# A change to a kernel

A Trainium2 kernel in Tile for eight cores. Each change is traced through the code before it is run; then its result is given, and at the end why.

## The inputs

From the reference program:

~~~python
kernel_name = 'mk_adaln_d1_jaxref_r8_2eb056'
~~~

The reference program's inputs, by name, type and shape, before any split over the cores:

~~~text
L0_attn_x: bfloat16 [2, 1024, 128]
L0_attn_W_dq: bfloat16 [128, 32]
L0_attn_W_uq: bfloat16 [32, 128]
L0_attn_W_dkv: bfloat16 [128, 32]
L0_attn_W_uk: bfloat16 [32, 128]
L0_attn_W_uv: bfloat16 [32, 128]
L0_attn_W_o: bfloat16 [128, 128]
L0_ffn_Wr1: bfloat16 [128, 32]
L0_ffn_br1: bfloat16 [32]
L0_ffn_Wr2: bfloat16 [32, 8]
L0_ffn_br2: bfloat16 [8]
L0_ffn_Ws1: bfloat16 [128, 512]
L0_ffn_bs1: bfloat16 [512]
L0_ffn_Ws2: bfloat16 [512, 128]
L0_ffn_bs2: bfloat16 [128]
L0_ffn_We1: bfloat16 [8, 128, 512]
L0_ffn_be1: bfloat16 [8, 512]
L0_ffn_We2: bfloat16 [8, 512, 128]
L0_ffn_be2: bfloat16 [8, 128]
L0_c: bfloat16 [2, 128]
L0_wmod: bfloat16 [128, 768]
~~~

## The kernel

This version passes the check below.

~~~python
import concourse.bass as bass
from concourse import mybir
import ml_dtypes
import numpy as np
F32 = mybir.dt.float32
BF16 = mybir.dt.bfloat16
ALU = mybir.AluOpType
ACTF = mybir.ActivationFunctionType
AX = mybir.AxisListType
ENG = mybir.EngineType
RG = [list(range(8))]
NEG = -1.0e30
S_LEN = 1024
NT = 8
NWARM = 0
T2 = 128
ORDER = [3, 7, 6, 5, 4, 2, 1, 0]
PIECES = [[3, 5, 6, 7], [0, 1, 2, 4]]
def runs(tiles):
    r = []
    for j, t in enumerate(tiles):
        if r and r[-1][1] + r[-1][2] == t:
            r[-1][2] += 1
        else:
            r.append([j, t, 1])
    return r
def input_shard_spec():
    cols = (None, ("core_b", "hbm"))
    return {
        "L0_attn_x": ("core_a", None, None),
        "L0_c": ("core_a", None),
        "L0_attn_W_uq": cols,
        "L0_attn_W_uk": cols,
        "L0_attn_W_uv": cols,
    }
def bc(ap, shape):
    return ap.to_broadcast(shape)
def kernel(tc, ins, outs):
    nc = tc.nc
    out = outs[0][:]
    ins = {k: v[:] for k, v in ins.items()}
    pe, act, dve, pool = nc.tensor, nc.scalar, nc.vector, nc.gpsimd
    import contextlib
    with contextlib.ExitStack() as ctx:
        ctx.enter_context(tc.manual_schedule(engines={ENG.Activation, ENG.PE, ENG.DVE, ENG.SP}))
        sb = ctx.enter_context(tc.sbuf_pool(name="sb", bufs=1))
        wk = ctx.enter_context(tc.sbuf_pool(name="wk", bufs=2))
        ps_mx = ctx.enter_context(tc.psum_pool(name="ps_mx", bufs=2))
        ps_ex = ctx.enter_context(tc.psum_pool(name="ps_ex", bufs=4))
        def bank(shape, dt, name):
            return ps_ex.tile(shape, dt, name=name, tag="ex")
        x = ins["L0_attn_x"]
        xs = sb.tile([128, NT, 128], BF16, name="xs")
        xr = x[0].rearrange("(t p) c -> p t c", p=128)
        crow = sb.tile([1, 128], BF16, name="crow")
        wmod = sb.tile([128, 6, 128], BF16, name="wmod")
        wmr = ins["L0_wmod"].rearrange("k (s d) -> k s d", s=6)
        wd = sb.tile([128, 64], BF16, name="wd")
        wu = sb.tile([32, 96], BF16, name="wu")
        nc.gpsimd.dma_start(out=wu[:, 0:32], in_=ins["L0_attn_W_uq"])
        nc.gpsimd.dma_start(out=wu[:, 32:64], in_=ins["L0_attn_W_uk"])
        nc.gpsimd.dma_start(out=wu[:, 64:96], in_=ins["L0_attn_W_uv"])
        nc.sync.dma_start(out=crow[:], in_=ins["L0_c"])
        nc.sync.dma_start(out=xs[:, 0:4, :], in_=xr[:, 0:4, :])
        nc.sync.dma_start(out=wmod[:, 0:2, :], in_=wmr[:, 0:2, :])
        nc.sync.dma_start(out=wd[:, 0:32], in_=ins["L0_attn_W_dq"])
        nc.sync.dma_start(out=wd[:, 32:64], in_=ins["L0_attn_W_dkv"])
        nc.sync.dma_start(out=xs[:, 4:8, :], in_=xr[:, 4:8, :])
        ftab = np.zeros((8, 128, 6), dtype=np.float32)
        for r in range(8):
            ftab[r, :, r // 4] = 1.0
            ftab[r, :, 2 + r % 4] = 1.0
        fd = nc.inline_tensor(ftab, name="c_flags")
        pid = nc.sync.partition_id()
        flags = sb.tile([128, 6], F32, name="flags")
        nc.sync.dma_start(out=flags[:], in_=fd[bass.ds(pid, 1), :, :].rearrange("o p f -> (o p) f"))
        eye = np.eye(128, dtype=np.float32)
        mq = np.where(np.tril(np.ones((128, 128))) > 0, 0.0, NEG).astype(np.float32)
        cd = nc.inline_tensor(np.concatenate([eye, mq, mq.T], axis=1).astype(ml_dtypes.bfloat16), name="c_masks")
        masks = sb.tile([128, 3, 128], BF16, name="masks")
        nc.scalar.dma_start(out=masks[:], in_=cd[:].rearrange("p (a b) -> p a b", a=3))
        identb = masks[:, 0, :]
        maskq = masks[:, 1, :]
        maskt = masks[:, 2, :]
        identf = sb.tile([128, 128], F32, name="identf")
        cent = sb.tile([128, 128], F32, name="cent")
        wz = sb.tile([128, 512], BF16, name="wz")
        dve.memset(wz[:], 0.0)
        dm = ps_mx.tile([128, 2, 512], F32, name="dm", tag="mx")
        qps = ps_mx.tile([128, 2, 512], F32, name="qps", tag="mx")
        def warm(n):
            for _ in range(n):
                pe.matmul(dm[:, 0, :], lhsT=wz[:, 0:128], rhs=wz[:], start=True, stop=True)
        warm(4)
        act.preload_act_table(ACTF.Exp)
        ones1 = sb.tile([1, 1], BF16, name="ones1")
        dve.memset(ones1[:], 1.0)
        mhalf = sb.tile([128, NT], F32, name="mhalf")
        pool.memset(mhalf[:], -0.5)
        econst = sb.tile([128, 8], F32, name="econst")
        pool.memset(econst[:], 2.718281828459045)
        Qc = sb.tile([128, NT, 4, 32], BF16, name="Qc")
        Kc = sb.tile([128, NT, 4, 32], BF16, name="Kc")
        Vt = sb.tile([128, NT, 4, 32], BF16, name="Vt")
        dve.memset(Qc[:, :, :, 24:32], 0.0)
        dve.memset(Kc[:, :, :, 25:32], 0.0)
        dve.memset(Kc[:, :, :, 24:25], 1.0)
        pool.memset(Vt[:, :, :, 9:32], 0.0)
        pool.memset(Vt[:, :, :, 8:9], 1.0)
        cps = bank([128, 512], F32, "cps")
        pe.matmul(cps[:, 0:1], lhsT=crow[:], rhs=ones1[:], start=True, stop=True)
        warm(2)
        th = sb.tile([128, 1], F32, name="th")
        act.activation(th[:], cps[:, 0:1], ACTF.Tanh, scale=0.5)
        scu = sb.tile([128, 1], F32, name="scu")
        dve.scalar_tensor_tensor(scu[:], th[:], 1.0, cps[:, 0:1], ALU.add, ALU.mult)
        sc = sb.tile([128, 1], F32, name="sc")
        dve.tensor_scalar(sc[:], scu[:], 0.5, None, ALU.mult)
        sch = sb.tile([128, 2], BF16, name="sch")
        dve.tensor_scalar(sch[:, 0:1], scu[:], 0.5, None, ALU.mult)
        dve.tensor_tensor(sch[:, 1:2], sc[:], sch[:, 0:1], ALU.subtract)
        xT = sb.tile([128, S_LEN], BF16, name="xT")
        qkv = sb.tile([128, NT, 96], F32, name="qkv")
        st = sb.tile([128, NT, 6], F32, name="st")
        rstd = [sb.tile([128, 4], F32, name=f"rstd{i}") for i in range(2)]
        dd = [sb.tile([128, 4], F32, name=f"dd{i}") for i in range(2)]
        d2 = [sb.tile([128, 4], F32, name=f"d2{i}") for i in range(2)]
        s2 = [sb.tile([128, 4], F32, name=f"s2{i}") for i in range(2)]
        ve = [sb.tile([128, 4], F32, name=f"ve{i}") for i in range(2)]
        KQT = sb.tile([128, 2, S_LEN], BF16, name="KQT")
        KT = KQT[:, 0, :]
        QT = KQT[:, 1, :]
        KTs = sb.tile([128, S_LEN], BF16, name="KTs")
        QTm = sb.tile([128, S_LEN], BF16, name="QTm")
        def stats(hf):
            hs = slice(4 * hf, 4 * hf + 4)
            for t in range(4 * hf, 4 * hf + 4):
                dve.bn_stats(st[:, t, :], xs[:, t, :])
            dve.tensor_tensor(dd[:, hs], st[:, hs, 1], st[:, hs, 4], ALU.subtract)
            dve.scalar_tensor_tensor(s2[:, hs], st[:, hs, 2], 128e-5, st[:, hs, 5], ALU.add, ALU.add)
            dve.scalar_tensor_tensor(d2[:, hs], dd[:, hs], 0.25, dd[:, hs], ALU.mult, ALU.mult)
            dve.scalar_tensor_tensor(ve[:, hs], s2[:, hs], 1.0 / 128, d2[:, hs], ALU.mult, ALU.add)
            pool.tensor_tensor(rstd[:, hs], ve[:, hs], mhalf[:, hs], ALU.pow)
        def stats_a(ts):
            for t in ts:
                dve.bn_stats(st[:, t, :], xs[:, t, :])
        def stats_b(hf):
            hs = slice(4 * hf, 4 * hf + 4)
            dve.tensor_tensor(dd[hf][:], st[:, hs, 1], st[:, hs, 4], ALU.subtract)
            dve.scalar_tensor_tensor(s2[hf][:], st[:, hs, 2], 128e-5, st[:, hs, 5], ALU.add, ALU.add)
            dve.scalar_tensor_tensor(d2[hf][:], dd[hf][:], 0.25, dd[hf][:], ALU.mult, ALU.mult)
            dve.scalar_tensor_tensor(ve[hf][:], s2[hf][:], 1.0 / 128, d2[hf][:], ALU.mult, ALU.add)
            pool.tensor_tensor(rstd[hf][:], ve[hf][:], mhalf[:, 0:4], ALU.pow)
        def xtrans(hf):
            cs = slice(512 * hf, 512 * hf + 512)
            xps = bank([128, 4, 128], BF16, "xps")
            for j in range(4):
                pe.transpose(xps[:, j, :], xs[:, 4 * hf + j, :], identb)
            act.copy(xT[:, cs], xps[:].rearrange("p a b -> p (a b)"))
        mps = bank([128, 512], F32, "mps")
        for i, seg in enumerate((1, 0)):
            pe.matmul(mps[:, i:i + 1], lhsT=wmod[:, seg, :], rhs=sch[:, 0:1], start=True, stop=False)
            pe.matmul(mps[:, i:i + 1], lhsT=wmod[:, seg, :], rhs=sch[:, 1:2], start=False, stop=True)
        ca1 = sb.tile([128, 1], F32, name="ca1")
        act.activation(ca1[:], mps[:, 0:1], ACTF.Copy, bias=1.0)
        sa1 = sb.tile([128, 1], F32, name="sa1")
        act.copy(sa1[:], mps[:, 1:2])
        dve.tensor_scalar(cent[:], identb, -1.0 / 128, None, ALU.add)
        stats_a(range(0, 4))
        stats_b(0)
        wps = bank([32, 256], BF16, "wps")
        pe.transpose(wps[:, 0:128], wd[:, 0:32], identb)
        pe.transpose(wps[:, 128:256], wd[:, 32:64], identb)
        wdt = sb.tile([32, 256], BF16, name="wdt")
        act.copy(wdt[:], wps[:])
        xtrans(0)
        weff_ps = bank([128, 512], F32, "weff_ps")
        pe.matmul(weff_ps[:, 0:32], lhsT=wdt[:, 0:128], rhs=wu[:, 0:32], start=True, stop=True)
        pe.matmul(weff_ps[:, 32:96], lhsT=wdt[:, 128:256], rhs=wu[:, 32:96], start=True, stop=True)
        wp = sb.tile([128, 96], F32, name="wp")
        dve.tensor_scalar(wp[:], weff_ps[:, 0:96], ca1[:], None, ALU.mult)
        weff = sb.tile([128, 96], F32, name="weff")
        w2ps = bank([128, 512], F32, "w2ps")
        pe.matmul(w2ps[:, 0:96], lhsT=cent[:], rhs=wp[:], start=True, stop=True)
        wh = sb.tile([128, 96], BF16, name="wh")
        wl = sb.tile([128, 96], BF16, name="wl")
        act.copy(wh[:], w2ps[:, 0:96])
        act.copy(weff[:], weff_ps[:, 0:96])
        stats_a(range(4, 6))
        dve.tensor_tensor(wl[:], w2ps[:, 0:96], wh[:], ALU.subtract)
        stats_a(range(6, 8))
        stats_b(1)
        xtrans(1)
        cst = sb.tile([128, 96], F32, name="cst")
        q4 = [qps[:, hf, :].rearrange("p (a b) -> p a b", a=4) for hf in range(2)]
        def qkv_mm(hf):
            for j in range(4):
                t = 4 * hf + j
                pe.matmul(q4[hf][:, j, 0:96], lhsT=xT[:, 128 * t:128 * t + 128], rhs=wh[:], start=True, stop=False)
                pe.matmul(q4[hf][:, j, 0:96], lhsT=xT[:, 128 * t:128 * t + 128], rhs=wl[:], start=False, stop=True)
        def qkv_ev(hf, c):
            hs = slice(4 * hf, 4 * hf + 4)
            w = c.stop - c.start
            dve.tensor_tensor(qkv[:, hs, c], q4[hf][:, :, c], bc(rstd[hf][:].unsqueeze(2), [128, 4, w]), ALU.mult)
        qf = [sb.tile([128, 4, 32], F32, name=f"qf{hf}") for hf in range(2)]
        def heads(ap):
            return ap.rearrange("p t (h d) -> p t h d", h=4)
        def split_kq(hf):
            hs = slice(4 * hf, 4 * hf + 4)
            kin = heads(qkv[:, hs, 32:64])
            qin = heads(qf[hf][:])
            qkv_ev(hf, CK)
            qkv_ev(hf, CQ)
            dve.tensor_copy(Kc[:, hs, :, 0:8], kin)
            act.copy(Kc[:, hs, :, 16:24], kin)
            dve.tensor_tensor(qf[hf][:], qkv[:, hs, 0:32], bc(cst[:, 0:32].unsqueeze(1), [128, 4, 32]), ALU.add)
            dve.tensor_tensor(Kc[:, hs, :, 8:16], kin, Kc[:, hs, :, 0:8], ALU.subtract)
            dve.tensor_copy(Qc[:, hs, :, 0:8], qin)
            act.copy(Qc[:, hs, :, 8:16], qin)
            dve.tensor_tensor(Qc[:, hs, :, 16:24], qin, Qc[:, hs, :, 0:8], ALU.subtract)
        def split_v(hf):
            hs = slice(4 * hf, 4 * hf + 4)
            qkv_ev(hf, CV)
            vf = sb.tile([128, 4, 32], F32, name=f"vf{hf}")
            pool.tensor_tensor(vf[:], qkv[:, hs, 64:96], bc(cst[:, 64:96].unsqueeze(1), [128, 4, 32]), ALU.add)
            pool.tensor_copy(Vt[:, hs, :, 0:8], heads(vf[:]))
        def ktrans(hf, i):
            cs = slice(512 * hf, 512 * hf + 512)
            src = (Kc, Qc)[i]
            tps = bank([128, 512], BF16, "ktps")
            for j in range(4):
                pe.transpose(tps[:, 128 * j:128 * j + 128],
                             src[:, 4 * hf + j, :, :].rearrange("p h d -> p (h d)"), identb)
            if i == 0:
                act.copy(KQT[:, i, cs], tps[:])
                for p in range(2):
                    nc.sync.dma_start(out=KTs[64 * p:64 * p + 64, cs], in_=KQT[64 - 64 * p:128 - 64 * p, 0, cs])
            else:
                dve.tensor_copy(KQT[:, i, cs], tps[:])
        CQ, CK, CV = slice(0, 32), slice(32, 64), slice(64, 96)
        qkv_mm(0)
        cops = bank([128, 512], F32, "cops")
        pe.matmul(cops[:, 0:96], lhsT=bc(sa1[:], [128, 128]), rhs=weff[:], start=True, stop=True)
        act.copy(cst[:], cops[:, 0:96])
        split_kq(0)
        qkv_mm(1)
        warm(3)
        ktrans(0, 0)
        ktrans(0, 1)
        dve.tensor_copy(identf[:], identb)
        w1 = sb.tile([128, 9, 512], BF16, name="w1")
        w2 = sb.tile([128, 9, 4, 128], BF16, name="w2")
        nc.sync.dma_start(out=wmod[:, 2:6, :], in_=wmr[:, 2:6, :])
        wo = sb.tile([128, 128], BF16, name="wo")
        nc.sync.dma_start(out=wo[:], in_=ins["L0_attn_W_o"])
        b1 = sb.tile([128, 128], BF16, name="b1")
        b2 = sb.tile([9, 128], BF16, name="b2")
        wr1 = sb.tile([128, 32], BF16, name="wr1")
        wr2 = sb.tile([33, 8], BF16, name="wr2")
        br1r = sb.tile([1, 32], BF16, name="br1r")
        FI = sb.tile([128, 6, 128], BF16, name="FI")
        for i in range(6):
            pool.tensor_scalar(FI[:, i, :], identb, flags[:, i:i + 1], None, ALU.mult)
        dve.memset(b1[64:96, :], 0.0)
        r1s = [sb.tile([33, T2], BF16, name=f"r1_{i}") for i in range(2)]
        Gs = [sb.tile([T2, 9], BF16, name=f"G_{i}") for i in range(2)]
        for i in range(2):
            pool.memset(r1s[i][32:33, :], 1.0)
            pool.memset(Gs[i][:, 8:9], 1.0)
        iota8 = sb.tile([128, 8], F32, name="iota8")
        pool.iota(iota8[:], pattern=[[1, 8]], base=0, channel_multiplier=0,
                  allow_small_or_imprecise_dtypes=True)
        sbT = sb.tile([128, 1], F32, name="sbT")
        cbT = sb.tile([128, 1], F32, name="cbT")
        gs = sb.tile([128, 2, 128], F32, name="gs")
        gab = sb.tile([128, 2, 128], F32, name="gab")
        wob = sb.tile([128, 128], BF16, name="wob")
        br1 = sb.tile([32, 1], F32, name="br1")
        gbt = gab[:, 1, :]
        def clampg(dst, src, nm, shape):
            hi = wk.tile(shape, F32, name="hi" + nm, tag="ghi")
            lo = wk.tile(shape, F32, name="lo" + nm, tag="glo")
            sg = wk.tile(shape, F32, name="sg" + nm, tag="gsg")
            pool.tensor_scalar(hi[:], src, 0.25, None, ALU.max)
            pool.tensor_scalar(lo[:], src, -0.25, None, ALU.min)
            pool.tensor_scalar(sg[:], src, 0.0, None, ALU.is_ge)
            pool.tensor_tensor(hi[:], hi[:], lo[:], ALU.subtract)
            pool.tensor_tensor(hi[:], hi[:], sg[:], ALU.mult)
            pool.tensor_tensor(dst, hi[:], lo[:], ALU.add)
        def mod():
            gaps = bank([128, 512], F32, "gaps")
            for i, seg in enumerate((2, 5)):
                o = slice(128 * i, 128 * i + 128)
                for k in range(2):
                    pe.matmul(gaps[:, o], lhsT=bc(sch[:, k:k + 1], [128, 128]), rhs=wmod[:, seg, :],
                              start=(k == 0), stop=(k == 1))
            for i, seg in enumerate((3, 4)):
                for k in range(2):
                    pe.matmul(gaps[:, 256 + i:257 + i], lhsT=wmod[:, seg, :], rhs=sch[:, k:k + 1],
                              start=(k == 0), stop=(k == 1))
            pe.matmul(gaps[0:32, 260:261], lhsT=br1r[:], rhs=ones1[:], start=True, stop=True)
            act.copy(gs[:].rearrange("p b c -> p (b c)"), gaps[:, 0:256])
            act.copy(sbT[:], gaps[:, 256:257])
            act.activation(cbT[:], gaps[:, 257:258], ACTF.Copy, bias=1.0)
            act.copy(br1[:], gaps[0:32, 260:261])
            clampg(gab[:], gs[:], "a", [128, 2, 128])
            pool.tensor_tensor(wob[:], gab[:, 0, :], wo[:], ALU.mult)
        pm = sb.tile([128, NT, 2, 4], F32, name="pm")
        def chunks(qt):
            n = 128 * (qt + 1)
            return [(0, n)] if n <= 512 else [(0, 512), (512, n)]
        class MUnit:
            def __init__(self, qt, p, a, b):
                self.qt, self.p, self.a, self.b = qt, p, a, b
                self.last = b == 128 * (qt + 1)
            def masks(self):
                self.mx = ps_mx.tile([128, 2, 512], F32, name="mx", tag="mx")
                if self.last:
                    for j in range(2):
                        pe.matmul(self.mx[:, j, self.b - 128 - self.a:self.b - self.a], lhsT=identb, rhs=maskq,
                                  start=True, stop=False, skip_group_check=True)
            def scores(self):
                qt, a, b, mx = self.qt, self.a, self.b, self.mx
                h0 = 2 * self.p
                for j in range(2):
                    hp = slice(32 * (h0 + j), 32 * (h0 + j) + 32)
                    pe.matmul(mx[:, j, 0:b - a], lhsT=QT[hp, 128 * qt:128 * qt + 128], rhs=KT[hp, a:b],
                              start=not self.last, stop=True, skip_group_check=True, tile_position=(32 * (h0 + j), 0))
                if a == 0 and self.last:
                    dve.tensor_reduce(Qc[:, qt, h0:h0 + 2, 24:25], mx[:, :, 0:b], AX.X, ALU.max, negate=True)
                else:
                    dve.tensor_reduce(pm[:, qt, a // 512, h0:h0 + 2], mx[:, :, 0:b - a], AX.X, ALU.max)
                    if a:
                        dve.tensor_reduce(Qc[:, qt, h0:h0 + 2, 24:25],
                                          pm[:, qt, :, h0:h0 + 2].rearrange("p s h -> p h s"), AX.X, ALU.max,
                                          negate=True)
        def fin(qt, p):
            q0 = 128 * qt
            rows = slice(64 - 64 * p, 128 - 64 * p)
            tps = bank([128, 512], F32, "ftps")
            pe.matmul(tps[rows, 0:128], lhsT=Qc[:, qt, 2 * p:2 * p + 2, :].rearrange("p h d -> p (h d)"), rhs=identb,
                      start=True, stop=True, tile_position=(0, 64 - 64 * p))
            act.copy(QTm[rows, q0:q0 + 128], tps[rows, 0:128])
        pts = {}
        class EUnit:
            def __init__(self, qt, p, a, b):
                self.qt, self.p, self.a, self.b = qt, p, a, b
                self.ks = list(range(a // 128, b // 128))
                self.last = b == 128 * (qt + 1)
            def masks(self):
                used = self.b - self.a
                self.exs = [bank([128, 512], F32, "ex") for _ in range(2)]
                if self.last:
                    for j in range(2):
                        pe.matmul(self.exs[j][:, used - 128:used], lhsT=identb, rhs=maskt, start=True,
                                  stop=False, skip_group_check=True)
            def scores(self):
                q0 = 128 * self.qt
                h0 = 2 * self.p
                for i, k in enumerate(self.ks):
                    for j in range(2):
                        g = (h0 + j + 2) % 4
                        hs_ = slice(32 * g, 32 * g + 32)
                        pe.matmul(self.exs[j][:, 128 * i:128 * i + 128], lhsT=KTs[hs_, 128 * k:128 * k + 128],
                                  rhs=QTm[hs_, q0:q0 + 128], start=(i == 0 and not self.last), stop=True,
                                  skip_group_check=True, tile_position=(32 * g, 0))
            def exps(self):
                used = self.b - self.a
                h0 = 2 * self.p
                for j in range(2):
                    pt = wk.tile([128, 512], BF16, name="pt", tag="pt", bufs=28)
                    act.activation(pt[:, 0:used], self.exs[j][:, 0:used], ACTF.Exp, scale=float(8 ** -0.5))
                    for i, k in enumerate(self.ks):
                        pts[self.qt, h0 + j, k] = pt[:, 128 * i:128 * i + 128]
        def piece_of(qt):
            for pi, tl in enumerate(PIECES):
                if qt in tl:
                    return pi, tl.index(qt)
        accs = {}
        snds = {}
        def pv(qt):
            accT = bank([128, 128], F32, "accT")
            for k in range(qt + 1):
                for h in range(4):
                    pe.matmul(accT[32 * h:32 * h + 32, :], lhsT=Vt[:, k, h, :], rhs=pts[qt, h, k],
                              start=(k == 0), stop=(k == qt), skip_group_check=True, tile_position=(0, 32 * h))
            accs[qt] = wk.tile([128, 128], F32, name="accs", tag="accs", bufs=3)
            act.copy(accs[qt][:], accT[:])
        def norm(qt):
            pi, j = piece_of(qt)
            if pi not in snds:
                snds[pi] = sb.tile([128, 8, 4, 8], BF16, name=f"snd{pi}")
            nrm = bank([128, 36], F32, "nrm")
            selr = identf[:].rearrange("p (h d) -> p h d", h=4)[:, :, 0:9]
            pe.matmul(nrm[:], lhsT=accs[qt][:], rhs=selr, start=True, stop=True)
            nv = nrm[:].rearrange("p (h d) -> p h d", h=4)
            rc = wk.tile([128, 4], F32, name="rc", tag="rc")
            dve.reciprocal(rc[:], nv[:, :, 8])
            dve.tensor_tensor(snds[pi][:, j:8:4, :, :], bc(nv[:, :, 0:8].unsqueeze(1), [128, 2, 4, 8]),
                              bc(rc[:].unsqueeze(1).unsqueeze(3), [128, 2, 4, 8]), ALU.mult)
        rcvs = {}
        def send(pi):
            rcv = sb.tile([128, 8, 32], BF16, name=f"rcv{pi}")
            with tc.collective(replica_groups=RG, shared_outs=[rcv[:]], sems=1) as cc:
                n = cc.remote_dma_broadcast_einops(rcv[:], snds[pi][:].rearrange("p s h d -> p s (h d)"),
                                                   remote_sem=cc.sems[0], rearrange="R p S f -> S p R f")
                cc.wait_inc(cc.sems[0], n, acquire=[rcv[:]])
            rcvs[pi] = rcv
        class Piece:
            pass
        def post_stages(pi):
            P = Piece()
            P.pi = pi
            def s0():
                atp = bank([128, T2], F32, "atp")
                for g in range(2):
                    pe.matmul(atp[:], lhsT=rcvs[pi][:, 4 * g:4 * g + 4, :].rearrange("p r f -> p (r f)"),
                              rhs=FI[:, g, :], start=(g == 0), stop=(g == 1))
                att_t = wk.tile([128, T2], BF16, name="att_t", tag="att_t")
                dve.tensor_copy(att_t[:], atp[:])
                P.att_t = att_t
            def s1():
                yps = bank([T2, 128], F32, "yps")
                for j, t in enumerate(PIECES[pi]):
                    pe.matmul(yps[:], lhsT=FI[:, 2 + j, :], rhs=xs[:, t, :], start=(j == 0), stop=False)
                pe.matmul(yps[:], lhsT=P.att_t[:], rhs=wob[:], start=False, stop=True)
                st2 = wk.tile([T2, 6], F32, name="st2", tag="st2")
                dve.bn_stats(st2[:], yps[:])
                mv = wk.tile([T2, 2], F32, name="mv", tag="mv")
                dve.bn_aggr(mv[:], st2[:])
                ve2 = wk.tile([T2, 1], F32, name="ve2", tag="ve2")
                dve.tensor_scalar(ve2[:], mv[:, 1:2], 1e-5, None, ALU.add)
                P.x1 = sb.tile([T2, 128], F32, name=f"x1_{pi}")
                act.copy(P.x1[:], yps[:])
                rs2 = wk.tile([T2, 1], F32, name="rs2", tag="rs2")
                pool.tensor_tensor(rs2[:], ve2[:], mhalf[0:T2, 0:1], ALU.pow)
                xn = wk.tile([T2, 128], F32, name="xn", tag="xn")
                dve.tensor_scalar(xn[:], P.x1[:], mv[:, 0:1], rs2[:], ALU.subtract, ALU.mult)
                P.xn = xn
            def s2():
                htp = bank([128, T2], F32, "htp")
                pe.transpose(htp[:], P.xn[:], identf[0:T2, 0:T2])
                P.hT = wk.tile([128, T2], BF16, name="hT", tag="hT")
                dve.tensor_scalar(P.hT[:], htp[:], cbT[:], sbT[:], ALU.mult, ALU.add)
            def r0():
                rps = bank([32, T2], F32, "rps")
                pe.matmul(rps[:], lhsT=wr1[:], rhs=P.hT[:], start=True, stop=True)
                dve.tensor_scalar(r1s[pi][0:32, :], rps[:], br1[:], 0.0, ALU.add, ALU.max)
            def r1_():
                lps = bank([T2, 8], F32, "lps")
                pe.matmul(lps[:], lhsT=r1s[pi][:], rhs=wr2[:], start=True, stop=True)
                g8 = wk.tile([T2, 8], F32, name="g8", tag="g8")
                i8 = wk.tile([T2, 8], mybir.dt.uint32, name="i8", tag="i8")
                lg = wk.tile([T2, 8], F32, name="lg", tag="lg")
                dve.tensor_copy(lg[:], lps[:])
                dve.max_with_indices(g8[:], i8[:], lg[:])
                nb = wk.tile([T2, 1], F32, name="nb", tag="nb")
                dve.tensor_scalar(nb[:], g8[:, 0:1], -0.5, None, ALU.mult)
                P.t8 = wk.tile([T2, 8], F32, name="t8", tag="t8")
                act.activation(P.t8[:], g8[:], ACTF.Tanh, bias=nb[:], scale=0.5)
                i8f = wk.tile([T2, 2], F32, name="i8f", tag="i8f")
                dve.tensor_copy(i8f[:], i8[:, 0:2])
                oh = wk.tile([T2, 2, 8], F32, name="oh", tag="oh")
                for k in range(2):
                    dve.tensor_scalar(oh[:, k, :], iota8[0:T2, :], i8f[:, k:k + 1], 0.5, ALU.is_equal, ALU.mult)
                P.op = wk.tile([T2, 8], F32, name="op", tag="op")
                P.om = wk.tile([T2, 8], F32, name="om", tag="om")
                dve.tensor_tensor(P.op[:], oh[:, 0, :], oh[:, 1, :], ALU.add)
                dve.tensor_tensor(P.om[:], oh[:, 1, :], oh[:, 0, :], ALU.subtract)
            def r2():
                den = wk.tile([T2, 8], F32, name="den", tag="den")
                dve.tensor_scalar(den[:], P.t8[:], -1.0, 1.0, ALU.mult, ALU.add)
                rden = wk.tile([T2, 8], F32, name="rden", tag="rden")
                dve.reciprocal(rden[:], den[:])
                ge = wk.tile([T2, 8], F32, name="ge", tag="ge")
                dve.scalar_tensor_tensor(ge[:], P.t8[:], 1.0, rden[:], ALU.add, ALU.mult)
                gz = wk.tile([T2, 1], F32, name="gz", tag="gz")
                dve.reduce_sum(gz[:], ge[:], AX.X)
                gr = wk.tile([T2, 1], F32, name="gr", tag="gr")
                dve.reciprocal(gr[:], gz[:])
                gd = wk.tile([T2, 1], F32, name="gd", tag="gd")
                dve.scalar_tensor_tensor(gd[:], ge[:, 1:2], ge[:, 0:1], gr[:], ALU.subtract, ALU.mult)
                P.tw = wk.tile([T2, 1], F32, name="tw", tag="tw")
                act.activation(P.tw[:], gd[:], ACTF.Tanh, scale=0.25)
            def r3():
                P.wgt = wk.tile([T2, 8], F32, name="wgt", tag="wgt")
                dve.scalar_tensor_tensor(P.wgt[:], P.om[:], P.tw[:], P.op[:], ALU.mult, ALU.add)
                dve.tensor_copy(Gs[pi][:, 0:8], P.wgt[:])
            def r4():
                gtp = bank([9, T2], BF16, "gtp")
                pe.transpose(gtp[:], Gs[pi][:], identb[0:T2, 0:T2])
                P.GT = wk.tile([9, T2], BF16, name="GT", tag="GT")
                dve.tensor_copy(P.GT[:], gtp[:])
            return P, [s0, s1, s2, r0, r1_, r2, r3, r4]
        order = [0, 1, 2, 3, 4, 5, 6, 7, 8]
        def ffn_stages(P):
            pairs = [order[g:g + 2] for g in range(0, 9, 2)]
            hold = {}
            def up(gi):
                es = pairs[gi]
                hps = ps_mx.tile([128, 2, 512], F32, name="hps", tag="mx")
                for i, e in enumerate(es):
                    g, r = (2, 64) if e == 8 else (i, 32 * i + 4 * e)
                    gp = slice(32 * g, 32 * g + 32)
                    pe.matmul(hps[:, i, :].rearrange("p (j t) -> p j t", j=4), lhsT=b1[gp, :],
                              rhs=bc(identb[gp, r:r + 4].unsqueeze(2), [32, 4, T2]), start=True, stop=False,
                              skip_group_check=True, tile_position=(32 * g, 0))
                for i, e in enumerate(es):
                    for j in range(4):
                        pe.matmul(hps[:, i, j * T2:j * T2 + T2], lhsT=w1[:, e, 128 * j:128 * j + 128], rhs=P.hT[:],
                                  start=False, stop=True, skip_group_check=True)
                a = wk.tile([128, 2, 512], BF16, name="aT", tag="aT", bufs=3)
                act.activation(a[:, 0:len(es), 0:4 * T2], hps[:, 0:len(es), 0:4 * T2], ACTF.Silu)
                hold[gi] = a
            def down(gi):
                es = pairs[gi]
                a = hold[gi]
                ops = bank([T2, 2, 128], F32, "ops")
                for i, e in enumerate(es):
                    for j in range(4):
                        pe.matmul(ops[:, i, :], lhsT=a[:, i, j * T2:j * T2 + T2], rhs=w2[:, e, j, :],
                                  start=(j == 0), stop=(j == 3 and e != 8))
                    if e == 8:
                        pe.matmul(ops[:, i, :], lhsT=P.GT[:], rhs=b2[:], start=False, stop=True)
                if gi == 0:
                    P.acc = sb.tile([T2, 128], F32, name=f"facc{P.pi}")
                for i, e in enumerate(es):
                    if e == 0:
                        dve.tensor_scalar(P.acc[:], ops[:, i, :], P.wgt[:, e:e + 1], None, ALU.mult)
                    elif e == 8:
                        P.osh = ops[:, i, :]
                    else:
                        dve.scalar_tensor_tensor(P.acc[:], ops[:, i, :], P.wgt[:, e:e + 1], P.acc[:], ALU.mult,
                                                 ALU.add)
            def pre():
                dve.tensor_tensor(P.acc[:], P.acc[:], gbt, ALU.mult)
                dve.tensor_tensor(P.acc[:], P.acc[:], P.x1[:], ALU.add)
            def done():
                pi = P.pi
                t = sb.tile([T2, 128], F32, name=f"osh{pi}")
                dve.tensor_tensor(t[:], P.osh, gbt, ALU.mult)
                o = sb.tile([T2, 128], BF16, name=f"o{pi}")
                dve.tensor_tensor(o[:], P.acc[:], t[:], ALU.add)
                og = sb.tile([T2, 8, 128], BF16, name=f"og{pi}")
                with tc.collective(replica_groups=RG, shared_outs=[og[:]], sems=1) as cc:
                    n = cc.remote_dma_broadcast_einops(og[:], o[:], remote_sem=cc.sems[0], repeat="R p f -> S p R f")
                    cc.wait_inc(cc.sems[0], n, acquire=[og[:]])
                for j, t0, n in runs(PIECES[pi]):
                    for b in range(2):
                        nc.sync.dma_start(out=out[b, 128 * t0:128 * t0 + 128 * n, :].rearrange("(r p) c -> p r c", p=128),
                                          in_=og[:, 4 * b + j:4 * b + j + n, :])
            seq = []
            for gi in range(5):
                seq.append(lambda gi=gi: up(gi))
                if gi:
                    seq.append(lambda gi=gi: down(gi - 1))
            seq.append(pre)
            seq.append(lambda: down(4))
            seq.append(done)
            return seq
        mlist = [MUnit(qt, p, a, b) for qt in ORDER for p in range(2) for a, b in chunks(qt)]
        ready, fins, todo = [], [], []
        left = {qt: 2 * len(chunks(qt)) for qt in ORDER}
        done_q = []
        def norm_q(qt):
            norm(qt)
            done_q.append(qt)
            for pi, tl in enumerate(PIECES):
                if qt in tl and all(t in done_q for t in tl):
                    send(pi)
        def slot(i, mu):
            if mu is None:
                while fins:
                    _, qt, p = fins.pop(0)
                    fin(qt, p)
                    ready.extend(EUnit(qt, p, a, b) for a, b in chunks(qt))
            eu = ready.pop(0) if ready else None
            if mu:
                mu.masks()
            if eu:
                eu.masks()
            if mu:
                mu.scores()
            if eu:
                eu.scores()
            while fins and fins[0][0] <= i - 2:
                _, qt, p = fins.pop(0)
                fin(qt, p)
                ready.extend(EUnit(qt, p, a, b) for a, b in chunks(qt))
            if mu and mu.last:
                fins.append((i, mu.qt, mu.p))
            if eu:
                eu.exps()
            due = [f for d, f in todo if d <= i]
            todo[:] = [(d, f) for d, f in todo if d > i]
            for f in due:
                f()
            if eu:
                qt = eu.qt
                left[qt] -= 1
                if left[qt] == 0:
                    todo.append((i + 1, lambda: pv(qt)))
                    todo.append((i + 2, lambda: norm_q(qt)))
        def load_weights():
            nc.sync.dma_start(out=b1[0:32, :], in_=ins["L0_ffn_be1"].rearrange("e (j i) -> (e j) i", i=128))
            nc.sync.dma_start(out=b1[32:64, :], in_=ins["L0_ffn_be1"].rearrange("e (j i) -> (e j) i", i=128))
            nc.sync.dma_start(out=b1[64:68, :], in_=ins["L0_ffn_bs1"].rearrange("(j i) -> j i", i=128))
            nc.sync.dma_start(out=b2[0:8, :], in_=ins["L0_ffn_be2"])
            nc.sync.dma_start(out=b2[8:9, :], in_=ins["L0_ffn_bs2"].unsqueeze(0))
            nc.sync.dma_start(out=wr1[:], in_=ins["L0_ffn_Wr1"])
            nc.sync.dma_start(out=wr2[0:32, :], in_=ins["L0_ffn_Wr2"])
            nc.sync.dma_start(out=wr2[32:33, :], in_=ins["L0_ffn_br2"].unsqueeze(0))
            nc.sync.dma_start(out=br1r[:], in_=ins["L0_ffn_br1"].unsqueeze(0))
            nc.sync.dma_start(out=w1[:, 8, :], in_=ins["L0_ffn_Ws1"])
            nc.sync.dma_start(out=w2[:, 8, :, :], in_=ins["L0_ffn_Ws2"].rearrange("(j p) c -> p j c", p=128))
            for e0 in (0, 4):
                nc.sync.dma_start(out=w1[:, e0:e0 + 4, :], in_=ins["L0_ffn_We1"][e0:e0 + 4].rearrange("e c i -> c e i"))
                for e in range(e0, e0 + 4):
                    nc.sync.dma_start(out=w2[:, e, :, :],
                                      in_=ins["L0_ffn_We2"][e].rearrange("(j p) c -> p j c", p=128))
        half1 = [lambda: (split_kq(1), split_v(0), split_v(1)),
                 lambda: (ktrans(1, 1), ktrans(1, 0))]
        for i, mu in enumerate(mlist):
            slot(i, mu)
            if i < 2:
                half1[i]()
            if i == 1:
                load_weights()
            if i == 12:
                mod()
        i = len(mlist)
        while ready or todo or fins:
            slot(i, None)
            i += 1
        PA, sA = post_stages(0)
        PB, sB = post_stages(1)
        for f in sA[:3]:
            f()
        fA = ffn_stages(PA)
        sA = sA[3:]
        for i, f in enumerate(fA):
            f()
            if i < 2:
                for g in sA[2 * i:2 * i + 2 + i]:
                    g()
            elif sB and i < len(fA) - 2:
                sB.pop(0)()
        for f in sB:
            f()
        for f in ffn_stages(PB):
            f()
~~~

## The check

Each version is built for the chip and then run in the instruction-level simulator with its race detector on. The run must end, and the outputs must be finite and agree with the reference within bounds. A version can fail by a data race, a semaphore race, a deadlock, NaN or inf, wrong values, a read of memory that it has not written, or a refusal by the build. The simulator fills memory that was never written with NaN and refuses most reads of bytes that still belong to an earlier tile. Tile gives a tile its slot at its first write; tiles of one tag take their slots in the order in which the code first writes them, while other ready work may be reordered; a deadlock over slots is found when the kernel is built.

## Change 1, to the kernel above

~~~diff
--- before.py
+++ after.py
@@ -132,15 +132,6 @@
         QT = KQT[:, 1, :]
         KTs = sb.tile([128, S_LEN], BF16, name="KTs")
         QTm = sb.tile([128, S_LEN], BF16, name="QTm")
-        def stats(hf):
-            hs = slice(4 * hf, 4 * hf + 4)
-            for t in range(4 * hf, 4 * hf + 4):
-                dve.bn_stats(st[:, t, :], xs[:, t, :])
-            dve.tensor_tensor(dd[:, hs], st[:, hs, 1], st[:, hs, 4], ALU.subtract)
-            dve.scalar_tensor_tensor(s2[:, hs], st[:, hs, 2], 128e-5, st[:, hs, 5], ALU.add, ALU.add)
-            dve.scalar_tensor_tensor(d2[:, hs], dd[:, hs], 0.25, dd[:, hs], ALU.mult, ALU.mult)
-            dve.scalar_tensor_tensor(ve[:, hs], s2[:, hs], 1.0 / 128, d2[:, hs], ALU.mult, ALU.add)
-            pool.tensor_tensor(rstd[:, hs], ve[:, hs], mhalf[:, hs], ALU.pow)
         def stats_a(ts):
             for t in ts:
                 dve.bn_stats(st[:, t, :], xs[:, t, :])
@@ -433,7 +424,7 @@
                 P.x1 = sb.tile([T2, 128], F32, name=f"x1_{pi}")
                 act.copy(P.x1[:], yps[:])
                 rs2 = wk.tile([T2, 1], F32, name="rs2", tag="rs2")
-                pool.tensor_tensor(rs2[:], ve2[:], mhalf[0:T2, 0:1], ALU.pow)
+                pool.tensor_scalar(rs2[:], ve2[:], -0.5, None, ALU.pow)
                 xn = wk.tile([T2, 128], F32, name="xn", tag="xn")
                 dve.tensor_scalar(xn[:], P.x1[:], mv[:, 0:1], rs2[:], ALU.subtract, ALU.mult)
                 P.xn = xn
~~~

### Trace

1. The diff has two hunks.
 - Hunk 1 deletes the local function `stats(hf)`. Its body names `st`, `xs`, `dd`, `s2`, `d2`, `ve`, `rstd` and `mhalf`.
 - Hunk 2, in `s1()` of `post_stages`, replaces `pool.tensor_tensor(rs2[:], ve2[:], mhalf[0:T2, 0:1], ALU.pow)` by `pool.tensor_scalar(rs2[:], ve2[:], -0.5, None, ALU.pow)`. It touches `rs2` and `ve2` (both [128, 1] F32 in `wk`, two slots each) and drops one read of `mhalf`. No PSUM bank, semaphore, tag or shape changes.

2. Hunk 1: is `stats` called anywhere? The startup calls are `stats_a(range(0, 4))`, `stats_b(0)`, `stats_a(range(4, 6))`, `stats_a(range(6, 8))` and `stats_b(1)`. In the tail, `post_stages` calls `dve.bn_stats` directly. No line calls `stats(`. The deleted body would also have indexed `dd[:, hs]` on a Python list, since `dd = [sb.tile(...) for i in range(2)]`, so a call would have failed while tracing. A function never called emits no instruction, wait or increment. Closed by those five call lines.

3. Hunk 2, operands. `rs2` is `wk.tile([T2, 1], F32)` with T2 = 128, so [128, 1] fp32. `ve2` is [128, 1] fp32 in `wk`, which is an SBUF pool. GpSimd may not touch PSUM; neither operand is there. The PSUM tile `yps` is read by `dve.bn_stats` and by `act.copy(P.x1[:], yps[:])`, not by the changed line.

4. Is the form legal on this engine? The argument order is out, in, scalar1, scalar2, op0. The kernel already issues `pool.tensor_scalar(hi[:], src, 0.25, None, ALU.max)` on fp32 SBUF with an immediate and None, and `pool.tensor_scalar(FI[:, i, :], identb, flags[:, i:i + 1], None, ALU.mult)`. So the instruction form on Pool is exercised here. `ALU.pow` on Pool is exercised as a `tensor_tensor` in `stats_b`: `pool.tensor_tensor(rstd[hf][:], ve[hf][:], mhalf[:, 0:4], ALU.pow)`. The combination, pow inside a Pool `tensor_scalar`, appears on no other line. The Trainium skill does not say which ALU ops a Pool `tensor_scalar` takes. Both halves are shown legal separately; the pair stays a small residual risk of a refusal by the build.

5. Is the operand order right for pow? With in0 = `ve2` and scalar -0.5, `tensor_scalar` computes in0 op scalar, as `dve.tensor_scalar(xn[:], P.x1[:], mv[:, 0:1], rs2[:], ALU.subtract, ALU.mult)` needs x1 minus mean. No reverse flag is passed. So the result is (var + 1e-5)^-0.5. A reversed order would give (-0.5)^ve2, which is NaN for fractional exponents, but the subtract line fixes the direction.

6. Values: `pool.memset(mhalf[:], -0.5)` filled the old exponent, and -0.5 is exact in fp32. The base is positive: the variance from `bn_aggr` plus `1e-5`. Exponent and base match the former ones, so `rs2` stays finite and equal in meaning.

7. Ordering around the new instruction. `ve2` is written by `dve.tensor_scalar(ve2[:], mv[:, 1:2], 1e-5, None, ALU.add)`, then read on Pool; the edge DVE to Pool comes from Tile's tracking of the tile. `rs2` goes from Pool to the DVE line for `xn`. Both edges existed with the same tiles. The lost edge is Pool reading `mhalf`, whose only writer is an early memset on the same engine. Does any wait depend on it? Nothing rewrites `mhalf`, a `bufs=1` tile in `sb` with its own name, so no release or reuse hangs on the dropped read.

8. Does `mhalf` remain used and allocated? `stats_b` still reads `mhalf[:, 0:4]`, so the memset stays live and `rstd` remains defined. Columns 4 to 7 go unread, harmlessly. SBUF size is unchanged.

9. Slots of tags `ve2` and `rs2`: bufs=2 and two pieces give first writes at PA's `s1` and PB's `s1`, two allocations in two slots. No third tile of either tag arises, so slot waits do not change. `manual_schedule` lists Activation, PE, DVE and SP; Pool is left out, so Pool work may be reordered. The instruction is still bound by `ve2` before it and by `xn` after it.

10. Weighing: hunk 1 removes dead code. Hunk 2 swaps a filled tensor for the same immediate. The riskiest new access is the Pool `tensor_scalar` with pow; its operand is written by the `ve2` line, and its form matches `clampg`'s lines with an op Pool already runs in `stats_b`. The only remaining doubt is an unseen builder rule about that pair. The forecast is a pass.

Verdict before the run: it passes the check (chance of passing: 95 in 100).

### Result

The version was refused by the build.

~~~text
AssertionError: tensor_scalar on nc.gpsimd: op0=pow and op1=bypass must each be one of bypass, add, subtract, mult, max, min, is_equal, is_gt, is_ge, is_le, is_lt, the Pool engine's TENSOR_SCALAR op set (neuron-cc: NCC_IXCG966 "Instruction engine check failed (Pool)"; a bit-vector op pair is a Vector-engine-only form there, NCC_IBIR766). not_equal and the bit-vector ops run on nc.vector.tensor_scalar; divide, pow, mod and abs_max on neither engine's tensor_scalar
~~~

## Why change 1 failed

Another version passed the same check. Against the failing version (the hunks that bear on the fault; 4 others are left out):

~~~diff
--- before.py
+++ after.py
@@ -424,9 +426,11 @@
                 P.x1 = sb.tile([T2, 128], F32, name=f"x1_{pi}")
                 act.copy(P.x1[:], yps[:])
                 rs2 = wk.tile([T2, 1], F32, name="rs2", tag="rs2")
-                pool.tensor_scalar(rs2[:], ve2[:], -0.5, None, ALU.pow)
+                pool.tensor_tensor(rs2[:], ve2[:], mhalf[0:T2, 0:1], ALU.pow)
                 xn = wk.tile([T2, 128], F32, name="xn", tag="xn")
-                dve.tensor_scalar(xn[:], P.x1[:], mv[:, 0:1], rs2[:], ALU.subtract, ALU.mult)
+                P.xg = sb.tile([T2, 128], F32, name=f"xg_{pi}")
+                pool.tensor_tensor(P.xg[:], P.x1[:], rgb[:], ALU.mult)
+                dve.tensor_scalar(xn[:], yps[:], mv[:, 0:1], rs2[:], ALU.subtract, ALU.mult)
                 P.xn = xn
             def s2():
                 htp = bank([128, T2], F32, "htp")
~~~

The fault is the line `pool.tensor_scalar(rs2[:], ve2[:], -0.5, None, ALU.pow)` in `s1()`. It puts op0=pow, with no op1 given (the `None` is the second scalar), on the Pool engine's `tensor_scalar`. The build reads the pair as op0=pow and op1=bypass and raises an AssertionError. The deciding rule comes from the message: each op must be one of bypass, add, subtract, mult, max, min, is_equal, is_gt, is_ge, is_le, is_lt. Bypass is in that list and pow is not. The message adds that divide, pow, mod and abs_max run on neither engine's `tensor_scalar`, so moving the same line to `nc.vector` would not have helped.

Shapes, values and order play no part: `rs2` and `ve2` are [128, 1] fp32 tiles in SBUF, and the refusal is on the op alone. The deletion of `stats` is inert, because nothing calls it.

The cure is the printed hunk's `pool.tensor_tensor(rs2[:], ve2[:], mhalf[0:T2, 0:1], ALU.pow)`. It takes the exponent from the tile filled by `pool.memset(mhalf[:], -0.5)` and uses the `tensor_tensor` form, which `stats_b` also uses for pow. That removes the illegal instruction rather than hiding it. The hunk's other lines, on `xg` and `yps`, are not needed for this.

On a chip. The build refuses this version, so no program exists and nothing reaches a chip.

The trace in hindsight. Step 4 went wrong. It joined two facts, that the Pool `tensor_scalar` form is in use and that `ALU.pow` is in use on Pool in `tensor_tensor`, and took the pair to be nearly proved. Op support belongs to an instruction, so neither fact covers the other. The step did say that the pair stands on no other line, yet left it a "small residual risk", and step 10 forecast a pass on it.

The printed code gave a hint. Both passing pow lines read a filled tile for one constant, `mhalf`, where an immediate would be shorter; that detour likely marks a form the builder refuses. The Pool `tensor_scalar` calls printed use max, min, is_ge and mult, all on the message's list. That was a reason for doubt, not a proof: the list itself first appears in the message.

Steps 5 and 6 reason about the result of an instruction that cannot be built. Steps 2, 3, 7, 8 and 9 hold against the code.

To carry over. When a change moves an ALU op from `tensor_tensor` to `tensor_scalar`, check that op against the set for that very instruction on that engine; the op in one form and the form with another op do not together show the pair legal.
